# A change to a kernel

A Trainium2 kernel in raw Bass. Each change is traced through the code before it is run; then its result is given, and at the end why.

## The inputs

From the reference program:

~~~python
kernel_name = 'mk_seq_postln_d1_jaxref_r8_26aad3'
_drawn_inputs = setup_inputs
def setup_inputs(seed: int=0):
    np.random.seed(seed)
    _w = jnp.asarray
    def _L0_attn_setup():
        import jax, jax.numpy as jnp
        import numpy as np
        import math
        NUM_HEADS = 8
        D_HEAD = 128
        DEPTH = 1
        LAMBDA_INIT = 0.8 - 0.6 * math.exp(-0.3 * DEPTH)
        EPS = 1e-05
        key = jax.random.key(seed)
        ks = jax.random.split(key, 10)
        B, N, D = (2, 256, 128)
        s = 0.02
        return {'X': jax.random.normal(ks[0], (B, N, D), jnp.float32), 'Wq': jax.random.normal(ks[1], (2 * D_HEAD * NUM_HEADS, D), jnp.float32) * s, 'Wk': jax.random.normal(ks[2], (2 * D_HEAD * NUM_HEADS, D), jnp.float32) * s, 'Wv': jax.random.normal(ks[3], (2 * D_HEAD * NUM_HEADS, D), jnp.float32) * s, 'Wo': jax.random.normal(ks[4], (D, 2 * D_HEAD * NUM_HEADS), jnp.float32) * s, 'lambda_q1': jax.random.normal(ks[5], (NUM_HEADS, D_HEAD), jnp.float32) * 0.1, 'lambda_k1': jax.random.normal(ks[6], (NUM_HEADS, D_HEAD), jnp.float32) * 0.1, 'lambda_q2': jax.random.normal(ks[7], (NUM_HEADS, D_HEAD), jnp.float32) * 0.1, 'lambda_k2': jax.random.normal(ks[8], (NUM_HEADS, D_HEAD), jnp.float32) * 0.1, 'rms_scale': jnp.ones((2 * D_HEAD,), jnp.float32)}
    _L0_attn_in = _L0_attn_setup()
    def _L0_ffn_setup():
        import jax, jax.numpy as jnp
        import numpy as np
        NUM_EXPERTS = 8
        EXPERT_CAPACITY = 2.0
        key = jax.random.key(seed)
        k1, k2, k3, k4 = jax.random.split(key, 4)
        B, T, C, H, E = (4, 512, 128, 512, NUM_EXPERTS)
        x = jax.random.normal(k1, (B, T, C), jnp.float32)
        gate_w = jax.random.normal(k2, (C, E), jnp.float32) * 0.02
        w1 = jax.random.normal(k3, (E, C, H), jnp.float32) * 0.02
        w2 = jax.random.normal(k4, (E, H, C), jnp.float32) * 0.02
        return {'x': x, 'gate_w': gate_w, 'w1': w1, 'w2': w2}
    _L0_ffn_in = _L0_ffn_setup()
    _d = {'L0_attn_X': _L0_attn_in['X'], 'L0_attn_Wq': _L0_attn_in['Wq'], 'L0_attn_Wk': _L0_attn_in['Wk'], 'L0_attn_Wv': _L0_attn_in['Wv'], 'L0_attn_Wo': _L0_attn_in['Wo'], 'L0_attn_lambda_q1': _L0_attn_in['lambda_q1'], 'L0_attn_lambda_k1': _L0_attn_in['lambda_k1'], 'L0_attn_lambda_q2': _L0_attn_in['lambda_q2'], 'L0_attn_lambda_k2': _L0_attn_in['lambda_k2'], 'L0_attn_rms_scale': _L0_attn_in['rms_scale'], 'L0_ffn_gate_w': _L0_ffn_in['gate_w'], 'L0_ffn_w1': _L0_ffn_in['w1'], 'L0_ffn_w2': _L0_ffn_in['w2']}
    _x0 = _d['L0_attn_X']
    _d['L0_attn_X'] = jax.random.normal(jax.random.fold_in(jax.random.key(seed), 1), (2, 1024, 128), dtype=_x0.dtype)
    del _x0
    return _d
def setup_inputs(seed=0):
    import zlib
    import numpy as np
    out = dict(_drawn_inputs(seed))
    spreads = {'L0_attn_rms_scale': (1.0, 0.2)}
    factors = {'L0_attn_lambda_k2': 3.025, 'L0_ffn_gate_w': 5.373, 'L0_ffn_w1': 4.805, 'L0_ffn_w2': 4.739}
    for name, (base, spread) in spreads.items():
        noise = np.random.default_rng([zlib.crc32(name.encode()), seed]).standard_normal(out[name].shape)
        drawn = base * np.exp(spread * noise) if base else spread * noise
        out[name] = jnp.asarray(drawn.astype(out[name].dtype))
    for name, factor in factors.items():
        out[name] = (out[name] * factor).astype(out[name].dtype)
    return out
~~~

## The kernel

This version passes the check below. Parts that the changes do not touch are left out, as marked.

~~~python
import concourse.bass as bass
from concourse import mybir
from contextlib import ExitStack
import math
F32 = mybir.dt.float32
F32R = mybir.dt.float32r
I32 = mybir.dt.int32
BF16 = mybir.dt.bfloat16
ALU = mybir.AluOpType
ACT = mybir.ActivationFunctionType
AX = mybir.AxisListType
def need(eng, sem, value):
    if value <= 0:
        return
    eng.wait_ge(sem, value)
def build(nc, X, XT, Wq, Wk, Wv, WvT, WoT, lq1, lk1, lq2, lk2, rms_scale, gate_w, w1, w2, out):
    B, N, D = X.shape
    H, DH = lq1.shape
    DV = 2 * DH
    E = gate_w.shape[1]
    F = w1.shape[2]
    P = 128
# ... lines 23 to 28 left out
    NC = 512
# ... lines 30 to 32 left out
    CAP = int(2.0 * N / E)
# ... lines 34 to 37 left out
    FT = F // P
    CT = CAP // P
    XW = D + E
    JOBS = B * E
# ... lines 42 to 44 left out
    LEVELS = 8
# ... lines 46 to 48 left out
    SC = 2
    LAST = [1, 2, 3, 4, 5, 6, 7, 9]
    assert LEVELS * LB == 32 and REP == 16 and E * TB == NC and CT == 2 and FT == 4 and NCH == 2
# ... lines 52 to 78 left out
    MEANS = [[(0, 8)], [(0, 4), (4, 8)], [(0, 4), (4, 8)], [(0, 4), (4, 8)]]
# ... lines 80 to 83 left out
    with ctx:
# ... lines 85 to 88 left out
        def sem(name):
            return ctx.enter_context(nc.semaphore(name))
# ... lines 91 to 118 left out
        ident = sb("ident", [P, P])
# ... lines 120 to 134 left out
        osq = sb("osq", [P, 2, DV])
# ... lines 136 to 153 left out
        rows = [xg0[:, 0:N], flat[:, 3 * N:4 * N]]
        tie = [xg0[:, N:2 * N], attn[:, 1, :]]
        misc = [xg0[:, N:2 * N], flat[:, N:2 * N]]
        gt, eq, ec, keep, sel, lc = ([misc[b][:, n * TB:(n + 1) * TB] for b in range(B)] for n in range(6))
        vals = [xg0[:, 2 * N:2 * N + TB], flat[:, N + 6 * TB:N + 7 * TB]]
        late = [xg0[:, 0:N], flat[:, 0:N]]
        bd = [late[b][:, 0:E * TB // 2].bitcast(BF16).rearrange("p (e t) -> p e t", t=TB) for b in range(B)]
        sgn = [[late[b][:, (h + 1) * E * TB // 2:(h + 2) * E * TB // 2].bitcast(BF16).rearrange("p (e t) -> p e t", t=TB)
                for h in range(CT)] for b in range(B)]
        acc_2 = attn[:, 1, :].rearrange("p (t d) -> p t d", d=D)
        def w_home(e):
            t = (q_hi, q_lo)[e // 4][:, :, :, :].rearrange("p a m n -> p (a m n)")[:, e % 4 * N:(e % 4 + 1) * N]
            return t.bitcast(F32).rearrange("p (w f c) -> p w f c", w=2, f=FT)
        raws = [w_home(e) for e in range(E)]
# ... lines 168 to 174 stand in the diff
                        *(attn[:, 1, n * CAP:(n + 1) * CAP] for n in range(2)),
                        *(t[:, :, :].rearrange("p m d -> p (m d)") for t in (wv_s, wot_s)))]
        xg = [a.rearrange("p (e k c) -> p e k c", k=CT, c=XW)
              for a in (xg0[:, :], flat[:, 4 * N - E * CT * XW:4 * N])]
        y_mix = [[t[:, n * CAP:(n + 1) * CAP].rearrange("p (k d) -> p k d", d=D) for t in (u_hi, u_lo)]
                 for n in range(2)]
        sum_t = flat[:, 0:N]
        tok_row = attn[:, 0, :].bitcast(I32)
        one_hot = [*([t[:, 1].rearrange("p k n -> p (k n)")[:, c * N:(c + 1) * N] for c in (2, 3)]
                     for t in (at_hi, at_lo)),
                   [xt_hi[:, 0:N], xt_hi[:, N:2 * N]], [xt_lo[:, 0:N], xt_lo[:, N:2 * N]]]
        tok_f = sb("tok_f", [P, CT, E])
        pick = sb("pick", [P, CAP], BF16)
        zero = sb("zero", [P, D])
        slot_row = sb("slot_row", [P, CAP])
        slot_neg = sb("slot_neg", [P, CT])
        slot_row_i = sb("slot_row_i", [P, CAP], I32)
# ... lines 192 to 229 left out
        xg_dram = [nc.dram_tensor(f"xg_dram{b}", (N, XW), F32).ap() for b in range(B)]
        acc_dram = [nc.dram_tensor(f"acc_dram{n}", (N, D), F32).ap() for n in range(2)]
        ring = [ps("ring_a", [P, N]), ps("ring_b", [P, N])]
        t_ps = ps("t_ps", [P, NC])
        x_ps = ps("x_ps", [P, NC])
        u_ps = ps("u_ps", [P, NC])
        o_ps = ps("o_ps", [P, NC])
        quarter = [ring[n // 2][:, (n % 2) * NC:(n % 2 + 1) * NC] for n in range(4)]
        spare = [o_ps[:, WWN:NC], x_ps[:, 0:NC - WWN]]
        half_ps = [[x_ps, x_ps], [t_ps, x_ps]]
        x1t_ps = [half_ps[0], [quarter[2], quarter[3]]]
        gate_sum = o_ps[:, WWN + QT * E:WWN + (QT + 1) * E]
        gate_ps = [o_ps[:, WWN:WWN + QT * E], t_ps[:, 0:QT * E]]
        cum_ps = [[x_ps, x_ps], [t_ps, x_ps]]
# ... lines 244 to 250 stand in the diff
        const_ready, eps_ready = sem("const_ready"), sem("eps_ready")
        xt_hi_done, xt_split, xk_hi_done, xk_split = (
            sem("xt_hi_done"), sem("xt_split"), sem("xk_hi_done"), sem("xk_split"))
        lam_prod, lam_sum, lam_exp, lam_diag, lam_ps, lam_ready, rms_ready = (
            sem("lam_prod"), sem("lam_sum"), sem("lam_exp"), sem("lam_diag"), sem("lam_ps"), sem("lam_ready"),
            sem("rms_ready"))
        m_ready, m_hi_done, m_split = sem("m_ready"), sem("m_hi_done"), sem("m_split")
        q_ready, q_hi_done, q_split = sem("q_ready"), sem("q_hi_done"), sem("q_split")
        q0_ready, q0_hi_done, q0_split = sem("q0_ready"), sem("q0_hi_done"), sem("q0_split")
        wt_hi_done, wt_split, wl_split, wp_ready, wp_hi_done, wp_split = (
            sem("wt_hi_done"), sem("wt_split"), sem("wl_split"), sem("wp_ready"), sem("wp_hi_done"), sem("wp_split"))
        scores_ready, negmax_ready, prob_ready = sem("scores_ready"), sem("negmax_ready"), sem("prob_ready")
        rs2_ready, coef_1_ready, coef_ready, scaled_ready, attn_ready = (
# ... lines 264 to 277 left out
        cand_ready, cnt_ready, hit_ready, votes_ready, step_ready, next_ready = (
            sem("cand_ready"), sem("cnt_ready"), sem("hit_ready"), sem("votes_ready"), sem("step_ready"),
            sem("next_ready"))
        tie_step, w_stored, vals_in = sem("tie_step"), sem("w_stored"), sem("vals_in")
        lim_ready, off_ready, pick_ready, bd_ready, tok_ready, tok_copied = (
            sem("lim_ready"), sem("off_ready"), sem("pick_ready"), sem("bd_ready"), sem("tok_ready"), sem("tok_copied"))
        cum_ready, sgn_ready, red_ready, idx_ready = (
            sem("cum_ready"), sem("sgn_ready"), sem("red_ready"), sem("idx_ready"))
        acc_zero, x2_sum, out_done = sem("acc_zero"), sem("x2_sum"), sem("out_done")
        xg_stored, pn_stored = ([sem(f"{n}{b}") for b in range(B)] for n in ("xg_stored", "pn_stored"))
        acc_stored = sem("acc_stored")
        m_stored, m_in, ww_stored, ww_in = sem("m_stored"), sem("m_in"), sem("ww_stored"), sem("ww_in")
        scattered = [sem(f"scattered{n}") for n in range(2)]
# ... lines 291 to 299 stand in the diff
            sem("sum_turned"))
        sum_copied = sem("sum_copied")
        O_HOME = {116: quarter[0], 117: quarter[1], 118: quarter[2], 119: quarter[3],
                  120: quarter[0], 121: quarter[1], 122: quarter[2], 123: quarter[3],
                  124: u_ps, 125: t_ps, 126: x_ps, 127: o_ps}
        def o_bank(t):
            return O_HOME.get(t, o_ps)
        def u_parts(g):
            return (u_hi2, u_lo2) if g == 30 else (u_hi[:, :], u_lo[:, :])
        def t_bank(t, half):
            return x_ps if half == 0 and t > 124 else t_ps
        block = ctx.enter_context(nc.Block())
        def means(n, c=QT - 1):
            return sum(len(m) for m in MEANS[:n]) + [hi > c for _, hi in MEANS[n]].index(True) + 1
# ... lines 314 to 320 stand in the diff
        def _(sp):
            wq_v = Wq.rearrange("(h m e) d -> h e m d", m=2, e=P)
            wk_v = Wk.rearrange("(h m e) d -> h e m d", m=2, e=P)
            wv_v = Wv.rearrange("(h m e) d -> h e m d", m=2, e=P)
            wvt_v = WvT.rearrange("d (h e) -> h d e", e=DV)
            wot_v = WoT.rearrange("(h m e) d -> h e m d", m=2, e=P)
            def load_qk(k):
                need(sp, m_ready, k)
                sp.dma_start(wq_s[:, :, :], wq_v[k % H]).then_inc(qk_in, 16)
                sp.dma_start(wk_s[:, :, :], wk_v[k % H]).then_inc(qk_in, 16)
            def load_vo(k):
                need(sp, wp_ready, k)
                need(sp, wl_split, k)
# ... lines 334 to 394 left out
            sp.dma_start(acc_dram[1].rearrange("(t p) d -> p t d", p=P),
                         zero[:, :].unsqueeze(1).broadcast_to([P, QT, D])).then_inc(acc_zero, 16)
# ... lines 397 to 422 left out
            for e in range(E):
# ... lines 424 to 427 left out
                sp.dma_start(raws[e][:, 0], w1_v[e]).then_inc(w_in[e % WSEM], 16)
                sp.dma_start(raws[e][:, 1], w2_v[e]).then_inc(w_in[e % WSEM], 16)
# ... lines 430 to 440 left out
            for n in range(2):
                sp.wait_ge(scattered[n], 16 * CT * (E + SC) // 2)
# ... lines 443 to 459 left out
        def _(pool):
            pool.memset(ident[:, :], 0.0).then_inc(const_ready, 1)
# ... lines 462 to 466 left out
            pool.affine_select(out=ident[:, :], in_=ident[:, :], compare_op=ALU.not_equal, fill=1.0, base=0,
# ... lines 468 to 474 left out
            pool.iota(slot_row_i[:, :], pattern=[[1, CAP]], base=0, channel_multiplier=0).then_inc(topk_const, 1)
# ... lines 476 to 487 left out
            def xk_lower(b, piece):
                pool.wait_ge(xk_hi_done, b + 1)
                s = slice(b * QT + 2 * piece, b * QT + 2 * piece + 2)
                pool.tensor_tensor(xk_lo[:, s, :], xres[:, s, :], xk_hi[:, s, :].bitcast(F32),
                                   ALU.subtract).then_inc(xk_split, 1)
            def ln_factors():
# ... lines 494 to 499 left out
                pool.tensor_tensor(stat[:, 3, c], stat[:, 2, c], root_d[:, :], ALU.mult).then_inc(ln_fac, 1)
# ... lines 501 to 504 left out
            def ln_pows_end(b):
# ... lines 506 to 508 left out
                if b == 0:
                    last_f.then_inc(ln_pow, 1)
                    pool.wait_ge(ln_pow, 2)
                    last_f = pool.tensor_tensor(shift_0[:, c], nmean[:, c], stat[:, 3, c], ALU.mult)
                last_f.then_inc(ln_fac, 1)
            def ln_center(h):
                s = slice(h * GT, (h + 1) * GT)
                pool.wait_ge(ln_mean, 1)
                pool.tensor_tensor(x1[:, s, :], x1[:, s, :], nmean[:, s].unsqueeze(2).broadcast_to([P, GT, D]),
                                   ALU.add).then_inc(ln_cent, 1)
            def ln_end(h):
                s = slice(h * GT, (h + 1) * GT)
                pool.wait_ge(ln_fac, 1)
                pool.tensor_tensor(x1[:, s, :], x1[:, s, :], stat[:, 3, s].unsqueeze(2).broadcast_to([P, GT, D]),
                                   ALU.mult).then_inc(ln_done, 1)
            def wl_part(k):
                par = k % 2
                pool.wait_ge(wt_hi_done, k + 1)
                pool.tensor_tensor(ww_lo[:, par, 0:DV], wvt_s[:, :], ww_hi[:, par, 0:DV].bitcast(F32),
                                   ALU.subtract).then_inc(wl_split, 1)
            def factor(t):
# ... lines 530 to 535 left out
                pool.tensor_tensor(coef_1[:, par:par + 1], rs2[:, par:par + 1], psum1[:, col:col + 1],
                                   ALU.mult).then_inc(coef_1_ready, 1)
# ... lines 538 to 540 left out
                pool.tensor_tensor(coef[:, par:par + 1], coef_1[:, par:par + 1], neglam[:, k % H:k % H + 1],
                                   ALU.mult).then_inc(coef_ready, 1)
                pool.tensor_tensor(s1sq[:, col:col + 1], psum1[:, col:col + 1], psum1[:, col:col + 1],
                                   ALU.mult).then_inc(s1sq_ready, 1)
                if t % GT == GT - 1:
# ... lines 546 to 548 left out
                    pool.tensor_tensor(es1[:, g4], s1sq[:, g4], eps_c[:, 0:1].broadcast_to([P, GT]),
                                       ALU.mult).then_inc(es1_ready, 1)
# ... lines 551 to 574 left out
            def gather_rows(q, k):
# ... lines 576 to 578 left out
                pool.indirect_dma_start(out=xg[b][:, q % E, k, :], out_offset=None, in_=xg_dram[b],
# ... lines 580 to 584 left out
            def scatter(q):
# ... lines 586 to 588 left out
                pool.wait_ge(y_scaled, y_count(q))
                if q >= E:
                    pool.wait_ge(acc_stored, 32)
                    need(pool, scattered[(q - 1) % 2], 16 * CT * ((q + 1) // 2))
                    for k in range(CT):
                        pool.indirect_dma_start(out=acc_x1, out_offset=where(q, k), in_=yr[q][:, k, :],
# ... lines 595 to 598 left out
                for k in range(CT):
                    pool.indirect_dma_start(out=acc_dram[q % 2], out_offset=where(q, k), in_=yr[q][:, k, :],
# ... lines 601 to 644 left out
            for q in range(E, JOBS):
                for k in range(CT):
                    gather_rows(q, k)
            for q in range(3, E + SC):
# ... lines 649 to 652 left out
        def _(act):
            act.wait_ge(lam_sum, 2)
            act.activation(lam_s[:, 2:4], lam_s[:, 0:2], ACT.Exp).then_inc(lam_exp, 1)
            for c in range(NCH):
                act.wait_ge(xt_in[c], 16)
                act.activation(xt_hi[:, c * NC:(c + 1) * NC], xt_raw[0][:, c * NC:(c + 1) * NC],
                               ACT.Copy).then_inc(xt_hi_done, 1)
            def q_round(k, m, c, src, lo=0):
                act.wait_ge(q_ready, q_count(k, m, c))
                act.activation(q_hi[:, k % 2, m, c * NC + lo:(c + 1) * NC], src[:, lo:NC],
                               ACT.Copy).then_inc(q_hi_done, 1)
# ... lines 664 to 668 left out
            def wh_part(k):
# ... lines 670 to 672 left out
                act.activation(ww_hi[:, k % 2, 0:DV], wvt_s[:, :], ACT.Copy).then_inc(wt_hi_done, 1)
            def at_high(t, half):
                g, c = t // GT, slice((t % GT) * P, (t % GT + 1) * P)
                act.wait_ge(t_ready, 2 * t + half + 1)
                if half == 0 and t % GT == 0:
                    need(act, u_ready, g - 1)
                act.activation(at_hi[:, g % 2, half * GT:(half + 1) * GT, c],
                               t_bank(t, half)[:, :].rearrange("p (k q) -> p k q", q=P),
                               ACT.Copy).then_inc(at_hi_done, 1)
# ... lines 682 to 690 left out
            def scale(t):
                par = t % 2
                act.wait_ge(coef_ready, t + 1)
                act.activation(prob[:, par, 1, :], prob[:, par, 1, :], ACT.Copy,
                               scale=coef[:, par:par + 1]).then_inc(scaled_ready, 1)
            def u_high(g):
                act.wait_ge(u_ready, g + 1)
                need(act, o_ready, GT * (g if g < 30 else g - 1))
                act.activation(u_parts(g)[0], (u_ps if g < 31 else o_ps)[:, :], ACT.Copy).then_inc(u_hi_done, 1)
            def out_square(t):
# ... lines 701 to 706 left out
                act.activation(osq[:, par, :], o_bank(t)[:, 0:DV], ACT.Square, accum_out=sums).then_inc(ssq_ready, 1)
            def x1t_copy(b, h):
                act.wait_ge(x1t_ready, 2 * b + h + 1)
                act.activation(x1t[b][:, h * NC:(h + 1) * NC], half_ps[b][h][:, :], ACT.Copy).then_inc(x1t_copied, 1)
            def gate_exps(b):
                act.wait_ge(gate_step, 6 * b + 2)
                act.activation(pr[:, b], pr[:, b], ACT.Exp).then_inc(gate_exp, 1)
            def gate_rep(h):
                act.wait_ge(gate_step, 11)
                act.activation(pr_rep[1][:, h * NC:(h + 1) * NC].rearrange("p (t e j) -> p t e j", e=E, j=REP),
                               pr[:, 1, h * GT:(h + 1) * GT].unsqueeze(3).broadcast_to([P, GT, E, REP]),
                               ACT.Copy).then_inc(gate_exp, 1)
            def rows_copy(b, h):
                act.wait_ge(rows_ready, 2 * b + h + 1)
                act.activation(rows[b][:, h * NC:(h + 1) * NC], half_ps[b][h][:, :], ACT.Copy).then_inc(rows_copied, 1)
            def signs(b, h):
                act.wait_ge(cum_ready, CT * b + h + 1)
                act.activation(sgn[b][h], cum_ps[b][h][:, :].rearrange("p (e t) -> p e t", t=TB), ACT.Sign,
                               bias=slot_neg[:, h:h + 1]).then_inc(sgn_ready, 1)
            def xs_round(q):
# ... lines 727 to 747 stand in the diff
                    xs_round(q + 1)
# ... lines 749 to 755 stand in the diff
                act.wait_ge(q0_ready, m + 1)
                act.activation(q_hi[:, 0, m, 0:P], (x_ps, t_ps)[m][:, 0:P], ACT.Copy).then_inc(q0_hi_done, 1)
            for G in range(TILES):
                k, s = (G - 1) // QT, (G - 1) % QT
                if G in G_XTHI:
                    c = G_XTHI.index(G)
                    act.wait_ge(xt_in[2], 16)
                    act.activation(xt_hi[:, N + c * NC:N + (c + 1) * NC], xt_raw[1][:, c * NC:(c + 1) * NC],
                                   ACT.Copy).then_inc(xt_hi_done, 1)
                if exists(G - LAG_T1 - 1):
                    at_high(G - LAG_T1 - 1, 0)
                if G < 2:
                    q_round(0, G, 0, (x_ps, t_ps)[G][:, :], P)
                if exists(G - LAG_E):
# ... lines 770 to 788 left out
                if exists(G - LAG_C):
                    scale(G - LAG_C)
# ... lines 791 to 803 left out
            scale(127)
# ... lines 805 to 827 left out
            for n in range(LAST[LEVELS - 1] + 1):
                ffn(n)
            signs(1, 0)
            signs(1, 1)
            for n in range(LAST[LEVELS - 1] + 1, 2 * JOBS + 3):
                ffn(n)
            for h in range(2):
                ln_squares(2, h)
                act.wait_ge(mixed, h + 1)
                act.activation(sum_t[:, h * NC:(h + 1) * NC], mix_ps[h][:, :], ACT.Copy).then_inc(sum_copied, 1)
# ... lines 838 to 840 left out
            for h in range(2):
                for j in range(h * GT, (h + 1) * GT):
                    last_x = act.activation(x1[:, j, :], x1[:, j, :], ACT.Identity, bias=shift_0[:, j:j + 1],
                                            scale=stat[:, 3, j:j + 1])
                last_x.then_inc(scaled_0, 1)
        @block.vector
        def _(dve):
            own = grp[:, :].rearrange("p (e j) -> p e j", j=REP)[:, :, 0]
            dve.wait_ge(lam_in_s, 64)
            for n in range(2):
                dve.tensor_tensor(lam_pr[:, n, :], lam_in[:, 2 * n, :], lam_in[:, 2 * n + 1, :],
                                  ALU.mult).then_inc(lam_prod, 1)
# ... lines 853 to 857 left out
            dve.tensor_scalar(slot_neg[:, :], slot_col_i[:, :], -1.0, -0.5, ALU.mult, ALU.add).then_inc(const_step, 1)
# ... lines 859 to 866 left out
            dve.tensor_scalar(tok_0[:, :], tok_j[:, :], 1.0, TB / 2.0, ALU.mult, ALU.add).then_inc(const_step, 1)
            dve.wait_ge(const_step, 12)
            dve.tensor_scalar(tok_rows[:, :], own, tok_0[:, :], None, ALU.mult).then_inc(const_step, 1)
            dve.tensor_copy(grp_b[:, :], grp[:, :]).then_inc(const_step, 1)
            dve.wait_ge(lam_exp, 1)
            dve.tensor_tensor(lam_s[:, 0:1], lam_s[:, 3:4], lam_s[:, 2:3], ALU.subtract).then_inc(lam_sum, 1)
# ... lines 873 to 876 left out
            dve.tensor_scalar(lam_d[:, :], ident[0:H, 0:H], lam_s[:, 1:2], None, ALU.mult).then_inc(lam_diag, 1)
            def m_parts(k, src):
# ... lines 879 to 881 left out
                dve.tensor_scalar(m_hi[:, :, :], src, SCALE, None, ALU.mult).then_inc(m_hi_done, 1)
                dve.wait_ge(m_hi_done, k + 1)
                dve.scalar_tensor_tensor(out=m_lo[:, :, :], in0=src, scalar=SCALE, in1=m_hi[:, :, :].bitcast(F32),
                                         op0=ALU.mult, op1=ALU.subtract).then_inc(m_split, 1)
            def q_part(k, m, c, src, lo=0):
                cols = slice(c * NC + lo, (c + 1) * NC)
                dve.wait_ge(q_hi_done, q_count(k, m, c))
                dve.tensor_tensor(q_lo[:, k % 2, m, cols], src[:, lo:NC], q_hi[:, k % 2, m, cols].bitcast(F32),
                                  ALU.subtract).then_inc(q_split, 1)
            def xt_lower(n):
# ... lines 892 to 894 left out
                dve.tensor_tensor(xt_lo[:, cols], xt_raw[b][:, c * NC:(c + 1) * NC], xt_hi[:, cols].bitcast(F32),
                                  ALU.subtract).then_inc(xt_split, 1)
# ... lines 897 to 902 left out
            def at_low(t, half):
                g = t // GT
                c, k = slice((t % GT) * P, (t % GT + 1) * P), slice(half * GT, (half + 1) * GT)
                dve.wait_ge(at_hi_done, 2 * t + half + 1)
                dve.tensor_tensor(at_lo[:, g % 2, k, c], t_bank(t, half)[:, :].rearrange("p (k q) -> p k q", q=P),
                                  at_hi[:, g % 2, k, c].bitcast(F32), ALU.subtract).then_inc(at_split, 1)
            def u_low(g):
                hi, lo = u_parts(g)
                dve.wait_ge(u_hi_done, g + 1)
                dve.tensor_tensor(lo, (u_ps if g < 31 else o_ps)[:, :], hi.bitcast(F32),
                                  ALU.subtract).then_inc(u_split, 1)
            def add_out(t):
# ... lines 915 to 919 left out
                dve.scalar_tensor_tensor(out=dst, in0=o_bank(t)[:, DV:WWN], scalar=col,
                                         in1=dst, op0=ALU.mult, op1=ALU.add, accum_out=sums).then_inc(y_added, 1)
            def wt_parts(k):
                dve.wait_ge(vo_in, 48 * (k + 1))
                for m in range(2):
                    dve.tensor_scalar(wot_s[:, m, :], wot_s[:, m, :], rms_c[:, m:m + 1], None,
                                      ALU.mult).then_inc(wt_split, 1)
            def wp_parts(k):
# ... lines 928 to 932 left out
                dve.tensor_tensor(ww_lo[:, par, DV:WWN], x_ps[:, 0:D], ww_hi[:, par, DV:WWN].bitcast(F32),
                                  ALU.subtract).then_inc(wp_split, 1)
            def ln_means(n, m):
                lo, hi = MEANS[n][m]
                c = slice((n % B) * QT + lo, (n % B) * QT + hi)
                if n < B:
                    dve.wait_ge(y_added, BT * (n + 1) - QT + hi)
                else:
                    dve.wait_ge(x2_sum, QT * (n - B) + hi)
                dve.tensor_scalar(nmean[:, c], rsum[:, c], -1.0 / D, None, ALU.mult).then_inc(ln_mean, 1)
# ... lines 943 to 945 left out
            def ln_vars(h):
                c = slice(QT + h * GT, QT + (h + 1) * GT)
                dve.wait_ge(ln_sq, (h + 1) * GT)
                dve.tensor_scalar(stat[:, 1, c], stat[:, 0, c], 1.0 / D, EPS, ALU.mult, ALU.add).then_inc(ln_var, 1)
            def ln_vars_end(b):
# ... lines 951 to 955 left out
                dve.tensor_scalar(stat[:, 1, c], stat[:, 0, c], 1.0 / D, EPS, ALU.mult, ALU.add).then_inc(ln_var, 1)
            def ln_end(n, h):
# ... lines 958 to 960 left out
                for c in range(h * GT, (h + 1) * GT):
                    j = (n % B) * QT + c
                    last_x = dve.tensor_scalar(x1[:, j, :], x1[:, j, :], nmean[:, j:j + 1], stat[:, 3, j:j + 1],
                                               ALU.add, ALU.mult)
                    if c % GT == GT - 1 or (n == 3 and c % 2 == 1):
                        last_x.then_inc(ln_done, 1)
            def add_parts(h):
                dve.wait_ge(x2_in[h], 32)
                for j in range(h * GT, (h + 1) * GT):
                    dve.scalar_tensor_tensor(out=x1[:, j, :], in0=x1[:, j, :], scalar=1.0, in1=acc_2[:, j, :],
                                             op0=ALU.mult, op1=ALU.add,
                                             accum_out=rsum[:, j:j + 1]).then_inc(x2_sum, 1)
            def add_mixed(h):
                dve.wait_ge(sum_turned, h + 1)
                dve.wait_ge(x2_in[h], 48)
                for c in range(GT):
                    j = QT + h * GT + c
                    dve.scalar_tensor_tensor(out=x1[:, j, :], in0=turn_ps[h][:, c * D:(c + 1) * D], scalar=1.0, in1=x1[:, j, :],
                                             op0=ALU.mult, op1=ALU.add,
                                             accum_out=rsum[:, j:j + 1]).then_inc(x2_sum, 1)
            def late_squares(h):
                dve.wait_ge(ln_mean, means(3, h * GT + GT - 1))
                for c in range(h * GT, (h + 1) * GT):
                    j = QT + c
                    dve.scalar_tensor_tensor(out=sq[3][:, c * D:(c + 1) * D], in0=x1[:, j, :], scalar=nmean[:, j:j + 1],
                                             in1=x1[:, j, :], op0=ALU.add, op1=ALU.mult,
# ... lines 987 to 990 left out
            def one_hots(n):
                dve.wait_ge(tok_f_ready, 1)
                dve.wait_ge(row_ready, 1)
                need(dve, mix_done, n + 1 - HOTS - SC)
# ... lines 995 to 997 left out
            def over_e(a):
                return a.unsqueeze(2).broadcast_to([P, QT, E])
# ... lines 1000 to 1002 left out
            def gate_center():
                dve.scalar_tensor_tensor(out=gate_c[:, :], in0=gate_sum, scalar=-1.0 / D, in1=gate_s[:, :],
                                         op0=ALU.mult, op1=ALU.add).then_inc(gate_centered, 1)
            def gate_max(b):
# ... lines 1007 to 1010 left out
                else:
                    dve.wait_ge(ln_fac, 3)
                    dve.tensor_tensor(pr[:, 1], lg, over_e(stat[:, 3, QT:2 * QT]), ALU.mult).then_inc(gate_scaled, 1)
# ... lines 1014 to 1017 left out
                dve.tensor_tensor(pr[:, b], lg, over_e(pst[:, 0, :]), ALU.subtract).then_inc(gate_step, 1)
            def gate_norm(b):
# ... lines 1020 to 1024 left out
                dve.tensor_tensor(pr[:, b], pr[:, b], over_e(pst[:, 2, :]), ALU.mult).then_inc(gate_step, 1)
            def gate_rep(b, tiles):
                dve.wait_ge(gate_step, 6 * b + 5)
                dve.tensor_copy(pr_rep[b][:, 0:tiles * P].rearrange("p (t e j) -> p t e j", e=E, j=REP),
                                pr[:, b, 0:tiles].unsqueeze(3).broadcast_to([P, tiles, E, REP])).then_inc(gate_step, 1)
# ... lines 1030 to 1037 left out
            def level_half(lv, h):
# ... lines 1039 to 1041 left out
                if h == 1:
                    dve.wait_ge(cnt_ready, 2 * (lv + 1))
                    dve.tensor_scalar(hit[:, :], cnt[:, 0:1], cnt[:, 1:2], CAP - 0.5, ALU.add,
                                      ALU.is_ge).then_inc(hit_ready, 1)
            def level_count(b, lv):
# ... lines 1047 to 1049 left out
                dve.tensor_scalar(hit[:, :], cnt[:, 0:1], CAP - 0.5, None, ALU.is_ge).then_inc(hit_ready, 1)
# ... lines 1051 to 1054 left out
            def level_step(b, lv):
# ... lines 1056 to 1058 left out
                dve.tensor_scalar(step[:, :], spare[b][:, 0:1], less, float(unit), ALU.add,
                                  ALU.mult).then_inc(step_ready, 1)
# ... lines 1061 to 1078 left out
            def ties_limit(b):
                dve.wait_ge(lim_ready, b + 1)
                dve.tensor_scalar(lim[:, :], spare[b][:, 0:1], -1.0, float(CAP), ALU.mult,
                                  ALU.add).then_inc(tie_step, 1)
            def ties_choose(b):
                dve.wait_ge(tie_step, 11 * b + 4)
                dve.scalar_tensor_tensor(out=keep[b], in0=ec[b], scalar=lim[:, :], in1=eq[b], op0=ALU.is_le,
                                         op1=ALU.mult).then_inc(tie_step, 1)
                dve.wait_ge(tie_step, 11 * b + 5)
                dve.scalar_tensor_tensor(out=sel[b], in0=keep[b], scalar=1.0, in1=gt[b], op0=ALU.mult, op1=ALU.add,
# ... lines 1089 to 1094 left out
            def ties_pick(b):
# ... lines 1096 to 1100 left out
                dve.scalar_tensor_tensor(out=pick[:, :], in0=slot_row[:, :], scalar=end[:, :], in1=begun,
                                         op0=ALU.is_lt, op1=ALU.mult).then_inc(pick_ready, 1)
            def ties_spread(b):
                dve.tensor_tensor(bd[b], cumg[:, :].unsqueeze(1).broadcast_to([P, E, TB]),
                                  own.unsqueeze(2).broadcast_to([P, E, TB]), ALU.mult).then_inc(bd_ready, 1)
            def token_copy(b):
                dve.wait_ge(tok_ready, b + 1)
                dve.tensor_copy(tok_c[:, :], spare[b][:, 2:2 + CT * E]).then_inc(tok_copied, 1)
            def indices(b, h):
                dve.wait_ge(sgn_ready, CT * b + h + 1)
                dve.reduce_sum(red[:, h, :], sgn[b][h], AX.X).then_inc(red_ready, 1)
                dve.wait_ge(tok_copied, b + 1)
                dve.wait_ge(red_ready, CT * b + h + 1)
                dve.scalar_tensor_tensor(out=idx[:, b, h, :], in0=red[:, h, :], scalar=-0.5,
                                         in1=tok_c[:, h * E:(h + 1) * E], op0=ALU.mult,
# ... lines 1116 to 1135 stand in the diff
            for m in range(2):
                dve.wait_ge(q0_hi_done, m + 1)
                dve.tensor_tensor(q_lo[:, 0, m, 0:P], (x_ps, t_ps)[m][:, 0:P], q_hi[:, 0, m, 0:P].bitcast(F32),
                                  ALU.subtract).then_inc(q0_split, 1)
            dve.wait_ge(lam_ps, 1)
            dve.tensor_copy(neglam[:, :], ring[1][:, NC:NC + H]).then_inc(lam_ready, 1)
            dve.wait_ge(rms_in, 16)
            dve.tensor_scalar(rms_c[:, :], rms_raw[:, :], (1.0 - LAMBDA_INIT) * math.sqrt(DV), None,
                              ALU.mult).then_inc(rms_ready, 1)
            def xk_round(b):
                dve.wait_ge(x_in[b], 16)
                s = slice(b * QT, (b + 1) * QT)
                dve.tensor_copy(xk_hi[:, s, :], xres[:, s, :]).then_inc(xk_hi_done, 1)
            for G in range(TILES):
# ... lines 1150 to 1249 left out
            for lv in range(LEVELS):
                level_count(1, lv)
                level_base(1, lv)
                for n in range(LAST[lv - 1] if lv else 0, LAST[lv]):
                    ffn(n)
                level_step(1, lv)
            last = LAST[LEVELS - 1]
            ties_count(1)
            ties_scan(1)
            ffn(last)
            ties_limit(1)
            ties_choose(1)
            ties_offset(1)
            ties_pick(1)
            ties_spread(1)
            token_copy(1)
            indices(1, 0)
            indices(1, 1)
            mix_tokens()
            for n in range(last + 1, 2 * JOBS):
# ... lines 1270 to 1277 stand in the diff
            for h in range(2):
                add_mixed(h)
                ln_means(3, h)
            late_squares(0)
            ln_vars_end(0)
            late_squares(1)
            ln_vars_end(1)
            for h in range(2):
                ln_end(3, h)
        @block.tensor
        def _(pe):
            def three(dst, a_hi, a_lo, b_hi, b_lo, start=True, stop=True):
                pe.matmul(dst, a_hi, b_hi, start=start, stop=False)
# ... lines 1291 to 1315 left out
            def transposes(t, half):
                if half == 0:
                    pe.wait_ge(attn_ready, t + 1)
                for k in range(GT):
                    kk = half * GT + k
                    last_t = pe.transpose(t_bank(t, half)[:, k * P:(k + 1) * P],
                                          attn[:, t % AB, kk * P:(kk + 1) * P], ident[:, :])
                last_t.then_inc(t_ready, 1)
# ... lines 1324 to 1332 left out
            def output(t):
                k, g, j = t // QT, t // GT, t % GT
                hi, lo = u_parts(g)
# ... lines 1336 to 1344 left out
                three(o_bank(t)[:, 0:WWN], hi[:, q], lo[:, q], ww_hi[:, k % 2, :], ww_lo[:, k % 2, :]).then_inc(o_ready, 1)
            def x1_transposes(b, h):
# ... lines 1347 to 1350 left out
                for j in range(GT):
                    last_t = pe.transpose(x1t_ps[b][h][:, j * P:(j + 1) * P], x1[:, b * QT + h * GT + j, :], ident[:, :])
                last_t.then_inc(x1t_ready, 1)
# ... lines 1354 to 1366 left out
            def row_transposes(b, h):
# ... lines 1368 to 1371 left out
                for j in range(GT):
                    last_r = pe.transpose(half_ps[b][h][:, j * P:(j + 1) * P],
                                          pr_rep[b][:, (h * GT + j) * P:(h * GT + j + 1) * P], ident[:, :])
# ... lines 1375 to 1538 left out
            def rows_in(q):
                pe.wait_ge(xg_in[q], 16 * CT)
                if q < 2:
                    pe.wait_ge(y_added, TILES - 3 * (1 - q))
                need(pe, xs_copied, q - 1)
                for k in range(CT):
                    last_x = pe.transpose(xs_ps[q % 2][:, k * P:(k + 1) * P], xg[q // E][:, q % E, k, 0:D], ident[:, :])
                last_x.then_inc(xs_ready, 1)
            def up(n):
                q, half = n // 2, n % 2
                if half == 0:
                    pe.wait_ge(xs_copied, q + 1)
                    if q < E:
                        pe.wait_ge(w_in[q % WSEM], w_count(q))
                need(pe, gelu_ready, n - 1)
                for f in range(2 * half, 2 * half + 2):
# ... lines 1555 to 1576 stand in the diff
                pe.wait_ge(hot_ready, CT * (m - SC + 1))
                for h in halves:
                    for k in range(CT):
                        for part in range(2):
                            last_m = pe.matmul(mix_ps[h][:, :], y_mix[m % 2][part][:, k, :],
                                               one_hot[m % HOTS][k][:, h * NC:(h + 1) * NC],
                                               start=(m == SC and k == 0 and part == 0),
                                               stop=(m == E - 1 and k == CT - 1 and part == 1))
                    if m == E - 1:
                        last_m.then_inc(mixed, 1)
                if m < E - 1 and halves[-1] == NCH - 1:
                    last_m.then_inc(mix_done, 1)
            def turn_sums(h):
                pe.wait_ge(sum_copied, h + 1)
                for j in range(GT):
                    last_t = pe.transpose(turn_ps[h][:, j * D:(j + 1) * D],
                                          sum_t[:, h * NC + j * P:h * NC + (j + 1) * P], ident[:, :])
# ... lines 1594 to 1601 stand in the diff
                    rows_in(E)
                if half == 0 and q + 1 < JOBS and q + 1 != E:
                    rows_in(q + 1)
                if q < JOBS:
                    up(n)
            def idle_work(dst, count):
                for _ in range(count):
                    pe.matmul(dst, ww_hi[:, 1, 0:P], ww_hi[:, 1, 0:WWN], start=True, stop=True)
            pe.wait_ge(y_added, 122)
            idle_work(ring[0][:, 0:WWN], 4)
            x1_transposes(1, 0)
            idle_work(ring[0][:, 0:WWN], 6)
            rows_in(0)
            idle_work(ring[0][:, 0:WWN], 2)
# ... lines 1616 to 1618 left out
            ffn(0)
            ffn(1)
            idle_work(quarter[2][:, 0:WWN], 6)
            row_transposes(1, 0)
            row_transposes(1, 1)
            idle_work(quarter[2][:, 0:WWN], 8)
            for lv in range(LEVELS):
                votes(1, lv)
                if lv < LEVELS - 1:
                    for n in range(LAST[lv] + 1, LAST[lv + 1] + 1):
                        ffn(n)
            last = LAST[LEVELS - 1]
            down(last - 2)
            limit(1)
            rows_in((last + 1) // 2 + 1)
            up(last + 1)
            offset(1)
            up(last + 2)
# ... lines 1637 to 1655 stand in the diff
                turn_sums(h)
_INS = ["L0_attn_X", "L0_attn_Wq", "L0_attn_Wk", "L0_attn_Wv", "L0_attn_lambda_q1",
        "L0_attn_lambda_k1", "L0_attn_lambda_q2", "L0_attn_lambda_k2", "L0_attn_rms_scale",
        "L0_ffn_gate_w", "L0_ffn_w1", "L0_ffn_w2"]
_TURNED = {"L0_attn_X": "L0_attn_X_T", "L0_attn_Wv": "L0_attn_Wv_T", "L0_attn_Wo": "L0_attn_Wo_T"}
def kernel(**inputs):
    import numpy as np
    import concourse.bacc as bacc
    from concourse.bass_utils import run_bass_kernel_spmd
    nc = bacc.Bacc("TRN2", target_bir_lowering=False, num_devices=1)
    laid = {name: np.ascontiguousarray(inputs[name]) for name in _INS}
    for name, turned in _TURNED.items():
        laid[turned] = np.ascontiguousarray(np.swapaxes(np.asarray(inputs[name]), -1, -2))
    arrays, aps = {}, {}
# ... lines 1670 to 1680 left out
~~~

## The check

Each version is built for the chip and then run in the instruction-level simulator with its race detector on. The run must end, and the outputs must be finite and agree with the reference within bounds. A version can fail by a data race, a semaphore race, a deadlock, NaN or inf, wrong values, a read of memory that it has not written, or a refusal by the build. The simulator fills memory that was never written with NaN and refuses most reads of bytes that still belong to an earlier tile. The race detector takes semaphore waits and drains, with what follows from them, as order. Queue order serves between TensorE's matmuls and transposes, except in the row-tile case below; on another engine it does not order a compute instruction's write after an earlier compute instruction's read, whatever the distance. It also counts as data races, when nothing orders them, two engines on one PSUM bank and 32-partition quadrant, reads included; two matmuls from different row tiles of one tiling mode into one bank and quadrant; and two Pool instructions in which different Q7 cores both read or both write the same 16 partitions, the cores being counted from each operand's start partition. A wait on an engine's compute instruction covers its earlier compute instructions. Most reads of SBUF or PSUM bytes last written under another tensor's name are refused, padding included.

## Change 1, to the kernel above

~~~diff
--- before.py
+++ after.py
@@ -168,7 +168,6 @@
         xs = [t[:, :, :].rearrange("p m d -> p (m d)") for t in (wq_s, wk_s)]
         g_s = [attn[:, 2 + n, :].rearrange("p (f c) -> p f c", c=CAP) for n in range(2)]
         u_hi2, u_lo2 = (xk_part(t, 0)[:, 2 * CAP:2 * CAP + NC] for t in (xk_hi, xk_lo))
-        yt = [osq[:, n, :] for n in range(2)]
         yr = [a.rearrange("p (k d) -> p k d", d=D)
               for a in (flat[:, N - CAP:N], flat[:, N + 7 * TB:N + 7 * TB + CAP],
                         *(raw_a[:, n * CAP:(n + 1) * CAP] for n in range(4)),
@@ -244,7 +243,7 @@
         mix_ps, turn_ps = [t_ps, x_ps], [u_ps, o_ps]
         xs_ps = [u_ps[:, 0:CAP], o_ps[:, 0:CAP]]
         up_ps = [quarter[0], quarter[1]]
-        dn_ps, yo_ps = quarter[2][:, 0:CAP], quarter[3][:, 0:CAP]
+        y_ps = [quarter[2][:, 0:D], quarter[3][:, 0:D]]
         xt_in = [sem(f"xt_in{n}") for n in range(3)]
         x_in = [sem(f"x_in{b}") for b in range(B)]
         qk_in, vo_in, lam_in_s, rms_in = sem("qk_in"), sem("vo_in"), sem("lam_in_s"), sem("rms_in")
@@ -291,9 +290,9 @@
         w_in = [sem(f"w_in{n}") for n in range(WSEM)]
         xg_in = [sem(f"xg_in{q}") for q in range(JOBS)]
         x2_in = [sem(f"x2_in{h}") for h in range(2)]
-        xs_ready, xs_copied, up_ready, gelu_ready, down_ready = (
-            sem("xs_ready"), sem("xs_copied"), sem("up_ready"), sem("gelu_ready"), sem("down_ready"))
-        yt_copied, y_ready, y_scaled = sem("yt_copied"), sem("y_ready"), sem("y_scaled")
+        xs_ready, xs_copied, up_ready, gelu_ready = (
+            sem("xs_ready"), sem("xs_copied"), sem("up_ready"), sem("gelu_ready"))
+        y_ready, y_scaled = sem("y_ready"), sem("y_scaled")
         late_sq, scaled_0 = sem("late_sq"), sem("scaled_0")
         row_ready, tok_f_ready, hot_ready, y_hi_done, mix_done, mixed, sum_turned = (
             sem("row_ready"), sem("tok_f_ready"), sem("hot_ready"), sem("y_hi_done"), sem("mix_done"), sem("mixed"),
@@ -314,7 +313,7 @@
         def w_count(e):
             return 32 * (e // WSEM + 1) + (32 * E if e % WSEM == 0 else 0)
         def y_count(q):
-            return q + 1 + min(q + 1, E + SC)
+            return CT * (q + 1)
         def exists(t):
             return 0 <= t < TILES
         @block.sync
@@ -727,21 +726,17 @@
                 act.wait_ge(xs_ready, q + 1)
                 need(act, up_ready, 2 * (q - 1))
                 act.activation(xs[q % 2], xs_ps[q % 2], ACT.Copy).then_inc(xs_copied, 1)
-            def y_scale(y):
-                act.wait_ge(y_ready, y + 1)
-                if y == 6:
+            def y_scale(m):
+                y, k = m // CT, m % CT
+                act.wait_ge(y_ready, m + 1)
+                if m == 6 * CT:
                     act.wait_ge(hit_ready, LEVELS * B)
-                for k in range(CT):
-                    act.activation(yr[y][:, k, :], yo_ps[:, k * D:(k + 1) * D], ACT.Copy,
-                                   scale=xg[y // E][:, y % E, k, D + y % E:D + y % E + 1]).then_inc(y_scaled, 1)
+                act.activation(yr[y][:, k, :], y_ps[k], ACT.Copy,
+                               scale=xg[y // E][:, y % E, k, D + y % E:D + y % E + 1]).then_inc(y_scaled, 1)
             def ffn(n):
                 q, half = n // 2, n % 2
-                if half == 0 and 0 <= q - 2 < JOBS:
-                    act.wait_ge(down_ready, q - 1)
-                    need(act, y_ready, q - 3)
-                    act.activation(yt[q % 2], dn_ps, ACT.Copy).then_inc(yt_copied, 1)
-                if half == 1 and 0 <= q - 2 < E + SC:
-                    y_scale(q - 2)
+                if 0 <= n - 3 < CT * (E + SC):
+                    y_scale(n - 3)
                 if n == 2 * E:
                     xs_round(E)
                 if half == 0 and q + 1 < JOBS and q + 1 != E:
@@ -749,7 +744,7 @@
                 if q < JOBS:
                     f = slice(2 * half, 2 * half + 2)
                     act.wait_ge(up_ready, n + 1)
-                    need(act, down_ready, q - 1)
+                    need(act, y_ready, CT * (q - 1))
                     act.activation(g_s[q % 2][:, f, :], up_ps[half].rearrange("p (f c) -> p f c", c=CAP),
                                    ACT.Gelu).then_inc(gelu_ready, 1)
             for m in range(2):
@@ -1116,20 +1111,17 @@
                                          op1=ALU.add).then_inc(idx_ready, 1)
             def ffn(n):
                 q, half = n // 2, n % 2
-                y = q - 2
-                if half == 1 and E + SC <= y < JOBS:
-                    dve.wait_ge(y_ready, y + 1)
+                m = n - 3
+                y, k = m // CT, m % CT
+                if E + SC <= y < JOBS:
+                    dve.wait_ge(y_ready, m + 1)
                     need(dve, mix_done, y - E - SC - 1)
                     hi, lo = y_mix[y % 2]
-                    dve.tensor_tensor(hi, yo_ps.rearrange("p (k d) -> p k d", d=D),
-                                      xg[1][:, y % E, :, D + y % E:D + y % E + 1].broadcast_to([P, CT, D]),
-                                      ALU.mult).then_inc(y_hi_done, 1)
-                    dve.wait_ge(y_hi_done, y - E - SC + 1)
-                    for k in range(CT):
-                        last_y = dve.scalar_tensor_tensor(out=lo[:, k, :], in0=yo_ps[:, k * D:(k + 1) * D],
-                                                          scalar=xg[1][:, y % E, k, D + y % E:D + y % E + 1],
-                                                          in1=hi[:, k, :].bitcast(F32), op0=ALU.mult, op1=ALU.subtract)
-                    last_y.then_inc(y_scaled, 1)
+                    weight = xg[1][:, y % E, k, D + y % E:D + y % E + 1]
+                    dve.tensor_scalar(hi[:, k, :], y_ps[k], weight, None, ALU.mult).then_inc(y_hi_done, 1)
+                    dve.wait_ge(y_hi_done, m - CT * (E + SC) + 1)
+                    dve.scalar_tensor_tensor(out=lo[:, k, :], in0=y_ps[k], scalar=weight, in1=hi[:, k, :].bitcast(F32),
+                                             op0=ALU.mult, op1=ALU.subtract).then_inc(y_scaled, 1)
             m_parts(0, ring[1][:, 0:2 * D])
             for n in range(NCH):
                 xt_lower(n)
@@ -1270,8 +1262,8 @@
                 ffn(n)
                 if 2 * (E + SC) <= n and n % 2 == 0:
                     one_hots((n - 2 * E) // 2)
-            ffn(2 * JOBS + 1)
-            ffn(2 * JOBS + 3)
+            for n in range(2 * JOBS, 2 * JOBS + 3):
+                ffn(n)
             for h in range(2):
                 add_parts(h)
                 ln_means(2, h)
@@ -1555,22 +1547,14 @@
                     last_u = pe.matmul(up_ps[half][:, (f % 2) * CAP:(f % 2 + 1) * CAP], raws[q % E][:, 0, f, :],
                                        xs[q % 2], start=True, stop=True)
                 last_u.then_inc(up_ready, 1)
-            def down(n):
-                q, half = n // 2, n % 2
-                if half == 0:
-                    need(pe, yt_copied, q)
-                pe.wait_ge(gelu_ready, n + 1)
-                for f in range(2 * half, 2 * half + 2):
-                    last_d = pe.matmul(dn_ps, raws[q % E][:, 1, f, :], g_s[q % 2][:, f, :],
+            def down(m):
+                q, k = m // CT, m % CT
+                pe.wait_ge(gelu_ready, 2 * q + 2)
+                need(pe, y_scaled, m - 1)
+                for f in range(FT):
+                    last_d = pe.matmul(y_ps[k], g_s[q % 2][:, f, k * P:(k + 1) * P], raws[q % E][:, 1, f, :],
                                        start=(f == 0), stop=(f == FT - 1))
-                if half == 1:
-                    last_d.then_inc(down_ready, 1)
-            def rows_out(q):
-                pe.wait_ge(yt_copied, q + 1)
-                need(pe, y_scaled, y_count(q - 1))
-                for k in range(CT):
-                    last_t = pe.transpose(yo_ps[:, k * P:(k + 1) * P], yt[q % 2][:, k * P:(k + 1) * P], ident[:, :])
-                last_t.then_inc(y_ready, 1)
+                last_d.then_inc(y_ready, 1)
             def mix(q, halves=range(NCH)):
                 m = q - E
                 pe.wait_ge(y_scaled, y_count(q))
@@ -1594,8 +1578,6 @@
                 last_t.then_inc(sum_turned, 1)
             def ffn(n):
                 q, half = n // 2, n % 2
-                if half == 1 and 0 <= q - 2 < JOBS:
-                    rows_out(q - 2)
                 if 0 <= n - 3 < 2 * JOBS:
                     down(n - 3)
                 if n == 2 * E:
@@ -1637,19 +1619,16 @@
             tokens(1)
             counts(1, 0)
             counts(1, 1)
-            rows_out((last + 2) // 2 - 2)
             down(last - 1)
             for n in range(last + 3, 2 * JOBS):
                 ffn(n)
                 if n >= 2 * (E + SC) + 6 and n % 2 == 0:
                     mix(n // 2 - 3)
             down(2 * JOBS - 3)
+            mix(JOBS - 3, [0])
             down(2 * JOBS - 2)
-            mix(JOBS - 3, [0])
-            rows_out(JOBS - 2)
+            mix(JOBS - 3, [1])
             down(2 * JOBS - 1)
-            mix(JOBS - 3, [1])
-            rows_out(JOBS - 1)
             mix(JOBS - 2)
             mix(JOBS - 1)
             for h in range(2):
~~~

### Trace

1. The diff, hunk by hunk.
   - `yt` (views of `osq`) is removed.
   - `dn_ps`/`yo_ps` become `y_ps`: 128 columns each of `quarter[2]` and `quarter[3]`, two banks of `ring_b`.
   - `down_ready` and `yt_copied` are dropped.
   - `y_count(q)` becomes 2(q+1).
   - ACT `y_scale` works per (job, k), at ffn n = m+3, for m < 20.
   - The gelu guard moves to `y_ready`.
   - DVE handles m = 20..31, one k at a time, and its tail runs n = 32..34.
   - PE `down(m)` writes tokens × D directly and `rows_out` goes. The tail order of `down` and `mix` changes.

2. Shapes of the new matmul. `g_s[q % 2][:, f, k*P:(k+1)*P]` is [128 F, 128 slots] as stationary. `raws[..][:, 1, f, :]` is [128 F, 128 D] as moving, since w_home splits 1024 columns into 2 × 4 × 128. The output is [128, 128] fp32, 512 bytes, inside one bank. The sum over f = 0..3 opens with start at f = 0. k = 0 and k = 1 use separate banks, so their accumulation groups do not disturb each other. The result is already slot-major, so dropping the transpose is right.

3. Operands on the other engines. ACT reads PSUM with a [P,1] scale from `xg`, as before. DVE `tensor_scalar` has one PSUM tensor and one SBUF pointer. `scalar_tensor_tensor` has in0 in PSUM and in1 in SBUF. The Trainium skill's PSUM page allows one PSUM tensor input to a VectorE instruction, and each has just one. `hi` is written before `lo` reads it, with `y_hi_done >= m-19` between; at m = 20 that is 1.

4. Does `g_s` reuse hold? Gelu for job q needs `y_ready >= 2(q-1)`. At q = 2 that is 2, so down(0) and down(1), the readers of g_s[0], are done. At q = 15 it is 28, covering job 13. Since PE increments in order, this closes.

5. Can the first trips deadlock?
   - `down(0)` at PE ffn(3) wants gelu 2, given by ACT ffn(1); up(1) is already issued.
   - `down(2)` wants y_scaled 1, from ACT ffn(3), which wants y_ready 1. That is met.
   - Around last = 9: down(7) wants y_scaled 6 (m = 5, ACT ffn(8)). up(10) wants gelu 9. up(11) wants gelu 10. ACT's `signs` waits for `counts`, issued after up(11). down(8) wants y_scaled 7 (m = 6, ACT ffn(9)) and gelu 10.
   
   All of these are supplied by earlier work.

6. The tail. DVE at m = 28 needs mix_done 3, which mix(12) gives at n = 30, before down(29). m = 30 needs 4, which `mix(JOBS - 3, [1])` gives before down(31). down(30) needs y_scaled 29 (m = 28), and down(31) needs 30. mix(14) wants 30 and mix(15) wants 32. No cycle appears here.

7. PSUM reuse inside ACT's range. `need(pe, y_scaled, m - 1)` means items 0..m-2 are scaled, so the last reader of `y_ps[m % 2]` is m-2. For m ≤ 19 every increment counted comes from ACT in queue order: down(12) waits for 11, the increment of m = 10. That is sound.

8. The handover from ACT to DVE: which increments can meet the count at m = 20 and 21?
   - down(20) waits `y_scaled >= 19`, hence ACT items 0..18, which frees `y_ps[0]` (last read by m = 18).
   - It raises y_ready to 21. DVE at ffn(23) waits `y_ready >= 21`; `need(dve, mix_done, 10 - 10 - 1)` is -1 and drops out. DVE then writes hi and lo and increments `y_scaled`.
   - ACT item 19 waits `y_ready >= 20` and increments `y_scaled` from another queue.
   
   The question is whether DVE item 20 is ordered after ACT item 19.

9. Testing for a hidden order.
   - DVE reaches ACT only through down(20), which has y_scaled 19 and `gelu_ready >= 22`. Gelu 22 is gelu(21), in ACT ffn(21), after y_scale(18). y_scale(19) stands in ACT ffn(22).
   - PE's up(23), just after down(20), needs gelu 22 again.
   - rows_in(12), in PE ffn(22), needs xs_copied 11, from ACT ffn(20).
   - DVE's `one_hots` at n = 20 and 22 prints no wait on ACT's scaling; its omitted lines follow the waits shown.
   
   No printed line orders item 20 after item 19.

10. Consequence. down(21) waits `y_scaled >= 20`. That value can be ACT 0..19, or ACT 0..18 plus DVE item 20. In the second case PE overwrites `y_ps[1]` while ACT item 19 still reads it. Pool's `scatter(9)` waits `y_count(9)` = 20 and is open the same way: it could send `yr[9]` before its second half is written. The removed chain made `rows_out(10)` wait for all twenty ACT increments before DVE's first item could exist; the new `m - 1` gives that up by one item.

11. Other places. `xs_ps` and `up_ps` are unchanged. `quarter[3]` is first written by down(1) at n = 4 rather than n = 5; its earlier gate use feeds `row_transposes(1, ..)` through lines partly left out, so that is not judged. `osq` merely loses users. The y_mix guards still count jobs: y = 12 needs mix_done 1, from mix(10).

12. Weighing. Shapes, reuse and progress hold. The fault is `y_scaled` being incremented by two unordered engines around 20, under waits of 20 in down(21) and scatter(9). The ambiguity of the semaphore stands on every schedule. The overwrite of `y_ps[1]` needs ACT to be late, and ACT usually gets there first, so the values would likely come out right. The forecast is a report of a wait that different increments can meet, with a data race as the second candidate.

Verdict before the run: it fails with a semaphore race (chance of passing: 7 in 100).

### Result

The version failed with a semaphore race.

~~~text
SemaphoreRace: DVE (I-7731) increments semaphore 239:y_scaled from 20 to 21 and is not ordered after PE (I-13341)'s wait for it >= 20, which can be met by Activation (I-5448) (incremented it to 20) and also by this update: on hardware the wait may pass after either.
~~~

## Trying a fix

Steps 8 to 10 found it. PE's `y_scaled` wait for 20 is `down(21)`'s; Activation's increment to 20 is item 19, DVE's from 20 to 21 is item 20. DVE must order its first increment after all twenty from ACT, which also protects `scatter(9)`.

~~~diff
--- before.py
+++ after.py
@@ -1116,4 +1116,6 @@
                 if E + SC <= y < JOBS:
                     dve.wait_ge(y_ready, m + 1)
+                    if m == CT * (E + SC):
+                        dve.wait_ge(y_scaled, m)
                     need(dve, mix_done, y - E - SC - 1)
                     hi, lo = y_mix[y % 2]
~~~

Before DVE's first increment only ACT raises `y_scaled`, so the new wait for 20 means ACT items 0 to 19. All DVE increments then follow those that `down(21)` and `scatter(9)` count. ACT item 19 needs only `down(19)` and earlier ACT work, so no cycle appears. The counts stay as they were. The remaining risk is a fault hidden behind this one, likely in the earlier use of `quarter[3]` or a left-out reuse of `yr`. Chance of passing: 87 in 100.

The patched version passed the check.

The run confirms the added wait: with DVE's first increment after ACT's twentieth, the check passes, though the patched version was not run on a chip. This cures the fault. It orders DVE item 20 on `y_ps[0]` behind ACT item 19 on `y_ps[1]`, an overlap given up, and keeps the rest of the change. The risks in `quarter[3]` and `yr` were guesses at left-out lines; no such fault was reported.

## Why change 1 failed

The message's rule decides the case: an increment that a wait for at least a count did not count is safe when it is ordered after the wait, or after the increments that the wait counted. DVE's item 20 is ordered after neither. It follows `down(20)`, which counts only ACT items 0 to 18, so it need not follow `down(21)`'s wait for 20 or ACT item 19. Before the change, DVE's first item waited for the `y_ready` of `rows_out(10)`, which itself waited for all of ACT's increments.

A chip is exposed too: if DVE's increment came before ACT's, `down(21)` could write `y_ps[1]` while ACT reads it. The Trainium skill's PSUM page says that the hardware does not arbitrate such a collision.

The trace in hindsight. The trace's forecast was right, and the cause is the reported one. Steps 8 to 10 decided it.

Step 9 is false in one place: the `xs_copied` 11 that `rows_in(12)` needs is raised by `xs_round(10)`, which ACT runs in ffn(18), where q + 1 = 10, not in ffn(20). That is still before `y_scale(19)` in ffn(22), so the step's conclusion stands.

Step 10's claim about the removed chain rests on the old `y_count(9)`, which was 10 + 10 = 20. Step 9 leaned partly on left-out `one_hots` lines, step 11 on left-out gate lines. The passing run bears out the progress that steps 5 and 6 found, in the simulator.

To carry over. When two engines raise one semaphore, take each wait for at least a count and check every increment that it does not count: it is safe when it is ordered after the wait, or after the increments that the wait counts. The handover from one engine to the other is the place to look first, above all when a wait there has been loosened. Where neither order holds, add one of them, for instance by making the second engine wait for the first engine's last increment, or give each engine its own semaphore.
